# A change to a kernel

A Trainium2 kernel in Tile. Each change is traced through the code before it is run; then its result is given, and at the end why.

## The kernel

This version passes the check below.

~~~python
import math
from contextlib import ExitStack
import numpy as np
import concourse.bass as bass
import concourse.tile as tile
from concourse import mybir
from concourse._compat import with_exitstack
F32 = mybir.dt.float32
F16 = mybir.dt.float16
AF = mybir.ActivationFunctionType
ALU = mybir.AluOpType
AX = mybir.AxisListType
PSUM = bass.MemoryType.PSUM
DRAM = bass.MemoryType.DRAM
H, D, C = 20, 8, 160
S, T, CE = 128, 77, 256
NIP, TT = 4, 73
NG, GH = 7, 3
GW = GH * T
SCALE = 1.0 / math.sqrt(D)
MROW = 96
KST = MROW + H
G = 4
NQ = G * S
TOK = G * T
NSTR = (3,2)
LAG = (10,12)
ACT_K = ()
PSB1 = {"A": 2, "B": 2, "M": 2}
PSB2 = {"A": 3, "B": 2, "M": 3}
def nheads(g):
    return min(GH, H - GH * g)
def tile_off(g, i):
    return 0 if i == 0 else nheads(g) * T - 128
def host_consts():
    kmask = np.zeros((72, GH), np.float32)
    for r in range(72):
        kmask[r, (r % 24) // D] = 1.0
    kind = np.zeros((H, NG, GW), np.float16)
    for h in range(H):
        g, j = divmod(h, GH)
        kind[h, g, j * T:(j + 1) * T] = -1.0
    vmask = np.zeros((128, 2, 2, 24), np.float32)
    vinit = np.zeros((128, NG, 2, 32), np.float32)
    for ty, g in ((0, 0), (1, NG - 1)):
        for i in range(2):
            for p in range(128):
                col = tile_off(g, i) + p
                if i == 1 and col < 128:
                    continue
                j = col // T
                vmask[p, ty, i, j * D:(j + 1) * D] = 1.0
    for g in range(NG):
        ty = 1 if g == NG - 1 else 0
        for i in range(2):
            for j in range(GH):
                jj = j if j < nheads(g) else 0
                vinit[:, g, i, 24 + j] = vmask[:, ty, i, jj * D]
    mv1 = np.zeros((128, H, 86), np.float16)
    mv1[:TT, :, 85] = 1.0
    vipm = np.zeros((80, H), np.float32)
    for n in range(NIP):
        for h in range(H):
            vipm[n * H + h, h] = 1.0
    ident = np.eye(128, dtype=np.float32)
    return {"c_kmask": kmask, "c_kind": kind, "c_vmask": vmask.reshape(128, -1), "c_vinit": vinit.reshape(128, -1),
            "c_mv1": mv1.reshape(128, -1), "c_vipm": vipm, "c_ident": ident, "c_ident16": ident.astype(np.float16)}
@with_exitstack
def xattn_kernel(ctx: ExitStack, tc: tile.TileContext, a: dict, out: bass.AP, layers=(0, 1, 2, 3)):
    nc = tc.nc
    x, ctx_t = a["x"], a["ctx_2048"]
    B = x.shape[0]
    NGRP = B // G
    NBT = min(B, 32)
    NA = B // NBT
    pools = {}
    def pool(name, bufs=1, space=None):
        kw = {"space": space} if space is not None else {}
        return ctx.enter_context(tc.tile_pool(name=name, bufs=bufs, **kw))
    cst = pool("cst")
    dram = pool("dram", 1, DRAM)
    pool_ps = ctx.enter_context(ExitStack())
    psum = pool_ps.enter_context(tc.tile_pool(name="psum0", bufs=2, space=PSUM))
    psb = {"M": 2}
    pro = ctx.enter_context(ExitStack())
    w = pro.enter_context(tc.tile_pool(name="wpro", bufs=2))
    def ps(tag, shape, dt=F32, name="m"):
        return psum.tile(shape, dt, name="ps_" + name, tag=tag, bufs=psb[tag])
    def ct(name, shape, dt=F32):
        return cst.tile(shape, dt, name=name, tag=name)
    ident = ct("ident", [128, 128])
    ident16 = ct("ident16", [128, 128], F16)
    kmask = ct("kmask", [72, GH])
    nc.sync.dma_start(kmask, a["c_kmask"])
    vmask = ct("vmask", [128, 2, 2, 24])
    vipm = ct("vipm", [80, H])
    fmask = ct("fmask", [S, 1])
    nc.sync.dma_start(ident, a["c_ident"])
    nc.sync.dma_start(ident16, a["c_ident16"])
    nc.sync.dma_start(vmask.rearrange("p a b c -> p (a b c)"), a["c_vmask"])
    nc.sync.dma_start(vipm, a["c_vipm"])
    nc.sync.dma_start(fmask, a["fside_S_0"].rearrange("(s o) -> s o", o=1))
    one16 = ct("one16", [128, 16, 1])
    nc.vector.memset(one16, 1.0)
    nc.scalar.preload_act_table_set("natural_log_exp_and_others")
    def load_w(W, transposed):
        kin = W.shape[1] if transposed else W.shape[0]
        nch = (kin + 127) // 128
        dst = w.tile([128, 2, C], F32, name="wld", tag="wld")
        if not transposed:
            for c in range(nch):
                n = min(128, kin - c * 128)
                nc.sync.dma_start(dst[:n, c, :], W[c * 128:c * 128 + n, :])
            return dst
        src = w.tile([128, 2, CE], F32, name="wsrc", tag="wsrc", bufs=1)
        nc.sync.dma_start(src[:, 0, :kin], W[0:128, :])
        nc.sync.dma_start(src[:32, 1, :kin], W[128:160, :])
        for c in range(nch):
            n = min(128, kin - c * 128)
            p_ = ps("M", [128, C])
            nc.tensor.transpose(p_[:n, 0:128], src[:, 0, c * 128:c * 128 + n], ident)
            nc.tensor.transpose(p_[:n, 128:160], src[:32, 1, c * 128:c * 128 + n], ident[:32, :32])
            nc.vector.tensor_copy(dst[:n, c, :], p_[:n])
        return dst
    names = {
        0: ("L0_xattn_to_q_w", "L0_xattn_to_k_w", "L0_xattn_to_v_w", "L0_xattn_to_out_w", "L0_xattn_to_out_b", False),
        1: ("L1_xattn_Wq", "L1_xattn_Wk", "L1_xattn_Wv", "L1_xattn_Wout", "L1_xattn_bout", False),
        2: ("L2_xattn_Wq", "L2_xattn_Wk", "L2_xattn_Wv", "L2_xattn_Wo", "L2_xattn_bo", True),
        3: ("L3_xattn_W_q", "L3_xattn_W_k", "L3_xattn_W_v", "L3_xattn_W_out", "L3_xattn_b_out", False),
    }
    wqh = ct("wqh", [128, 4, NG, 32], F16)
    wql = ct("wql", [128, 4, NG, 32], F16)
    wqr = ct("wqr", [96, 4, NG, 32], F16)
    for t_ in (wqh, wql, wqr):
        nc.gpsimd.memset(t_, 0.0)
    wkh = ct("wkh", [128, 2, 4 * C], F16)
    wkl = ct("wkl", [128, 2, 4 * C], F16)
    wvh = ct("wvh", [128, 2, 4 * C], F16)
    wvl = ct("wvl", [128, 2, 4 * C], F16)
    wo = ct("wo", [128, 3, 2, C])
    nc.gpsimd.memset(wo, 0.0)
    w3 = ct("w3", [128, C])
    w3r = ct("w3r", [128, G, C])
    nc.gpsimd.memset(w3r, 0.0)
    bias3 = ct("bias3", [S, C])
    def padq(t_, l, rows):
        return t_[rows, l, 0:6, 0:24], t_[rows, l, 6, 0:16]
    def gsplit(ap):
        return ap[:, 0:144].rearrange("p (g r) -> p g r", r=24), ap[:, 144:160]
    for l in (3, 0, 1, 2):
        nq, nk, nv, no, nb, tr = names[l]
        dq = load_w(a[nq], tr)
        m0, m1 = gsplit(dq[:, 0, :])
        r0, r1 = gsplit(dq[:32, 1, :])
        for (hi, lo, src_) in ((padq(wqh, l, slice(0, 128)), padq(wql, l, slice(0, 128)), (m0, m1)),):
            for k_ in range(2):
                nc.scalar.copy(hi[k_], src_[k_])
                nc.vector.tensor_tensor(lo[k_], src_[k_], hi[k_], ALU.subtract)
        rh0, rh1 = padq(wqr, l, slice(0, 32)), padq(wqr, l, slice(32, 64))
        rl = padq(wqr, l, slice(64, 96))
        for k_, src_ in enumerate((r0, r1)):
            nc.scalar.copy(rh0[k_], src_)
            nc.scalar.copy(rh1[k_], src_)
            nc.vector.tensor_tensor(rl[k_], src_, rh0[k_], ALU.subtract)
        for nm, hi, lo in ((nk, wkh, wkl), (nv, wvh, wvl)):
            dk = load_w(a[nm], tr)
            sl = slice(l * C, (l + 1) * C)
            nc.scalar.copy(hi[:, :, sl], dk)
            nc.vector.tensor_tensor(lo[:, :, sl], dk, hi[:, :, sl], ALU.subtract)
        if l == 3:
            nc.sync.dma_start(w3, a[no][0:128, :])
            for q_ in range(4):
                nc.sync.dma_start(w3r[32 * q_:32 * q_ + 32, q_, :], a[no][128:160, :])
            nc.sync.dma_start(bias3, a[nb].rearrange("(o c) -> o c", o=1).to_broadcast([S, C]))
        elif not tr:
            for g in range(NG):
                n = nheads(g) * D
                nc.sync.dma_start(wo[32 * (g % 4):32 * (g % 4) + n, l, g // 4, :], a[no][24 * g:24 * g + n, :])
            nc.sync.dma_start(wo[24:25, l, 0, :], a[nb].rearrange("(o c) -> o c", o=1))
        else:
            src = w.tile([128, 2, CE], F32, name="wsrc", tag="wsrc", bufs=1)
            nc.sync.dma_start(src[:, 0, :C], a[no][0:128, :])
            nc.sync.dma_start(src[:32, 1, :C], a[no][128:160, :])
            for g in range(NG):
                n = nheads(g) * D
                p_ = ps("M", [128, C])
                nc.tensor.transpose(p_[:n, 0:128], src[:, 0, 24 * g:24 * g + n], ident)
                nc.tensor.transpose(p_[:n, 128:160], src[:32, 1, 24 * g:24 * g + n], ident[:32, :32])
                nc.vector.tensor_copy(wo[32 * (g % 4):32 * (g % 4) + n, l, g // 4, :], p_[:n])
            nc.sync.dma_start(wo[24:25, l, 0, :], a[nb].rearrange("(o c) -> o c", o=1))
    ipnT = [ct(f"ipnT{i}", [128, 2, NA, 128], F16) for i in range(2)]
    kipd = [dram.tile([C + 8, B, NIP], F16, name=f"kipd{i}", tag=f"kipd{i}") for i in range(2)]
    vipd = dram.tile([NA, NIP, NBT, C], F32, name="vipd", tag="vipd")
    ipT = [w.tile([128, 2, NA, 128], F16, name=f"ipT{i}", bufs=1) for i in range(2)]
    if 3 in layers:
        wkip = load_w(a["L3_xattn_W_k_ip"], False)
        wvip = load_w(a["L3_xattn_W_v_ip"], False)
        wkiph = w.tile([128, 2, C], F16, name="wkiph", bufs=1)
        wkipl = w.tile([128, 2, C], F16, name="wkipl", bufs=1)
        wviph = w.tile([128, 2, C], F16, name="wviph", bufs=1)
        wvipl = w.tile([128, 2, C], F16, name="wvipl", bufs=1)
        for s_, h_, l_ in ((wkip, wkiph, wkipl), (wvip, wviph, wvipl)):
            nc.scalar.copy(h_, s_)
            nc.vector.tensor_tensor(l_, s_, h_, ALU.subtract)
        NT = NIP * NBT
        for i in range(2):
            nc.gpsimd.memset(ipT[i], 0.0)
            nc.gpsimd.memset(ipnT[i], 0.0)
        for ai in range(NA):
            ip = w.tile([128, CE], F32, name="ip", bufs=1)
            for n in range(NIP):
                nc.sync.dma_start(ip[n * NBT:(n + 1) * NBT, :], ctx_t[ai * NBT:(ai + 1) * NBT, TT + n, :])
            sq = w.tile([128, CE], F32, name="ipsq", bufs=1)
            nc.vector.tensor_tensor(sq[:NT], ip[:NT], ip[:NT], ALU.mult)
            ss = w.tile([128, 1], F32, name="ipss", bufs=1)
            nc.vector.tensor_reduce(ss[:NT], sq[:NT], AX.X, ALU.add)
            nc.vector.tensor_scalar(ss[:NT], ss[:NT], 1e-30, None, ALU.max)
            nc.scalar.activation(ss[:NT], ss[:NT], AF.Ln)
            nc.scalar.activation(ss[:NT], ss[:NT], AF.Exp, scale=0.5)
            nc.vector.tensor_scalar(ss[:NT], ss[:NT], 1e-12, None, ALU.max)
            rr = w.tile([128, 1], F32, name="iprr", bufs=1)
            nc.vector.reciprocal(rr[:NT], ss[:NT])
            ipn = w.tile([128, CE], F32, name="ipn", bufs=1)
            nc.vector.tensor_scalar(ipn[:NT], ip[:NT], rr[:NT], None, ALU.mult)
            for src_, dst_ in ((ip, ipT), (ipn, ipnT)):
                h_ = w.tile([128, 2, CE], F16, name="iphl", bufs=1)
                nc.scalar.copy(h_[:NT, 0], src_[:NT])
                nc.vector.tensor_tensor(h_[:NT, 1], src_[:NT], h_[:NT, 0], ALU.subtract)
                for i in range(2):
                    p_ = ps("M", [128, 2, 128], F16)
                    for c in range(2):
                        nc.tensor.transpose(p_[:, c, :NT], h_[:NT, i, c * 128:(c + 1) * 128], ident16[:NT, :NT])
                    nc.vector.tensor_copy(dst_[i][:, :, ai, :NT], p_[:, :, :NT])
        for m0, mn in ((0, 128), (128, 32)):
            p_ = ps("M", [128, NA, 128])
            k_ = 0
            for c in range(2):
                for wt, xt in ((wkiph, ipT[0]), (wkipl, ipT[0]), (wkiph, ipT[1])):
                    nc.tensor.matmul(p_[:mn], wt[:, c, m0:m0 + mn], xt[:, c], start=(k_ == 0), stop=(k_ == 5))
                    k_ += 1
            kh = w.tile([128, NA, NBT, NIP], F16, name="kiph", bufs=1)
            kl = w.tile([128, NA, NBT, NIP], F16, name="kipl", bufs=1)
            for ai in range(NA):
                pv_ = p_[:mn, ai, :NT].rearrange("p (n b) -> p b n", b=NBT)
                nc.scalar.copy(kh[:mn, ai], pv_)
                nc.vector.tensor_tensor(kl[:mn, ai], pv_, kh[:mn, ai], ALU.subtract)
            for i, t_ in enumerate((kh, kl)):
                fl = t_.rearrange("p a b n -> p (a b n)")
                nc.sync.dma_start(kipd[i][m0:m0 + mn].rearrange("r b n -> r (b n)"), fl[:mn])
                if mn == 32:
                    nc.sync.dma_start(kipd[i][C:C + 8].rearrange("r b n -> r (b n)"), fl[0:8])
        for ai in range(NA):
            p_ = ps("M", [128, C])
            k_ = 0
            for c in range(2):
                for wt, xt in ((wviph, ipT[0]), (wvipl, ipT[0]), (wviph, ipT[1])):
                    nc.tensor.matmul(p_, xt[:, c, ai, :], wt[:, c, :], start=(k_ == 0), stop=(k_ == 5))
                    k_ += 1
            vv = w.tile([128, C], F32, name="vipsb", bufs=1)
            nc.vector.tensor_copy(vv[:NT], p_[:NT])
            nc.sync.dma_start(vipd[ai].rearrange("n b c -> (n b) c"), vv[:NT])
    pro.close()
    pool_ps.close()
    kds = [[dram.tile([4 * C + 8, TOK], F16, name=f"kd{i}_{k}", tag=f"kd{i}_{k}") for k in range(2)] for i in range(NGRP)]
    vds = [dram.tile([TOK, 4 * C], F32, name=f"vd{i}", tag=f"vd{i}") for i in range(NGRP)]
    gds = [dram.tile([TT, 2, TOK], F16, name=f"gd{i}", tag=f"gd{i}") for i in range(NGRP)]
    xds = [dram.tile([S, G, C], F32, name=f"xd{i}", tag=f"xd{i}") for i in range(NGRP)]
    def xload(t_, src):
        nc.sync.dma_start(t_, src)
    def do_kv(gi):
        kd, vd = kds[gi], vds[gi]
        b0 = gi * G
        cf = ctx_t[b0:b0 + G].rearrange("b t f -> (b t) f")
        cx = w.tile([128, 3, CE], F32, name="cx", bufs=1)
        nc.sync.dma_start(cx[:, 0:2, :], cf[0:256].rearrange("(k p) f -> p k f", p=128))
        nc.sync.dma_start(cx[:52, 2, :], cf[256:308])
        ch = w.tile([128, 2, 3, CE], F16, name="ch", bufs=1)
        cT = [w.tile([128, 2, TOK], F16, name=f"cT{i}", bufs=1) for i in range(2)]
        for (n, sl) in ((128, slice(0, 2)), (52, slice(2, 3))):
            nc.gpsimd.tensor_copy(ch[:n, 0, sl], cx[:n, sl])
            nc.gpsimd.tensor_tensor(ch[:n, 1, sl], cx[:n, sl], ch[:n, 0, sl], ALU.subtract)
        for i in range(2):
            p_ = ps("M", [128, 2, TOK], F16, name="cT")
            for c in range(2):
                for k_, n in ((0, 128), (1, 128), (2, 52)):
                    nc.tensor.transpose(p_[:, c, k_ * 128:k_ * 128 + n], ch[:n, i, k_, c * 128:(c + 1) * 128], ident16[:n, :n])
            nc.scalar.copy(cT[i], p_)
        yield
        for m in range(5):
            p_ = ps("M", [128, TOK], name="kp")
            k_ = 0
            for c in range(2):
                for wt, xt in ((wkh, cT[0]), (wkl, cT[0]), (wkh, cT[1])):
                    nc.tensor.matmul(p_, wt[:, c, m * 128:(m + 1) * 128], xt[:, c], start=(k_ == 0), stop=(k_ == 5))
                    k_ += 1
            kh = w.tile([128, TOK], F16, name="kh")
            kl = w.tile([128, TOK], F16, name="kl")
            nc.scalar.copy(kh, p_)
            nc.vector.tensor_tensor(kl, p_, kh, ALU.subtract)
            nc.sync.dma_start(kd[0][m * 128:(m + 1) * 128, :], kh)
            nc.sync.dma_start(kd[1][m * 128:(m + 1) * 128, :], kl)
            if m == 4:
                nc.sync.dma_start(kd[0][640:648, :], kh[0:8])
                nc.sync.dma_start(kd[1][640:648, :], kl[0:8])
            yield
        for k_, n in ((0, 128), (1, 128), (2, 52)):
            vs = w.tile([128, 4 * C], F32, name="vs", bufs=1)
            for o0, on in ((0, 480), (480, 160)):
                p_ = ps("M", [128, 480], name="vp")
                i = 0
                for c in range(2):
                    for wt, xt in ((wvh, cT[0]), (wvl, cT[0]), (wvh, cT[1])):
                        nc.tensor.matmul(p_[:n, :on], xt[:, c, k_ * 128:k_ * 128 + n], wt[:, c, o0:o0 + on], start=(i == 0), stop=(i == 5))
                        i += 1
                nc.scalar.copy(vs[:n, o0:o0 + on], p_[:n, :on])
            nc.sync.dma_start(vd[k_ * 128:k_ * 128 + n, :], vs[:n])
            yield
        ai, bb = divmod(b0, NBT)
        p_ = ps("M", [TT, G, T], name="gram")
        for b in range(G):
            for part in range(2):
                k_ = 0
                for c in range(2):
                    for i, j in ((0, 0), (0, 1), (1, 0)):
                        lh = cT[i][:, c, b * T:b * T + TT]
                        if part == 0:
                            nc.tensor.matmul(p_[:, b, 0:TT], lh, cT[j][:, c, b * T:b * T + TT], start=(k_ == 0), stop=(k_ == 5))
                        else:
                            rh = ipnT[j][:, c, ai, :NIP * NBT].rearrange("p (n b) -> p n b", b=NBT)[:, :, bb + b]
                            nc.tensor.matmul(p_[:, b, TT:T], lh, rh, start=(k_ == 0), stop=(k_ == 5))
                        k_ += 1
        gg = w.tile([TT, 2, TOK], F16, name="gg", bufs=1)
        nc.scalar.copy(gg[:, 0], p_.rearrange("p b t -> p (b t)"))
        nc.vector.tensor_tensor(gg[:, 1], p_.rearrange("p b t -> p (b t)"), gg[:, 0], ALU.subtract)
        nc.sync.dma_start(gds[gi], gg)
    def nxt(lst):
        t_ = lst.pop(0)
        lst.append(t_)
        return t_
    def load_kblk(st, gi, l):
        kd, kb = kds[gi], kblks[st]
        nt = T if l < 3 else TT
        kc = w.tile([72, NG, TOK], F16, name="kc", tag="kc", bufs=1)
        for sl_, i in ((0, 0), (1, 1), (2, 0)):
            nc.sync.dma_start(kc[24 * sl_:24 * sl_ + 24], kd[i][l * C:l * C + 168, :].rearrange("(g r) t -> r g t", r=24))
        if l == 3:
            ki = w.tile([72, NG, G, NIP], F16, name="ki", tag=f"ki{st}", bufs=1)
            for sl_, i in ((0, 0), (1, 1), (2, 0)):
                nc.sync.dma_start(ki[24 * sl_:24 * sl_ + 24], kipd[i].rearrange("(g r) b n -> r g b n", r=24)[:, :, gi * G:gi * G + G, :])
        kcv = kc.rearrange("p g (b t) -> p b g t", b=G)
        for j in range(GH):
            ng = NG if j < 2 else NG - 1
            dst, src_, m_ = kb[0:72, :, 0:ng, j * T:j * T + nt], kcv[:, :, 0:ng, 0:nt], kmask[0:72, j:j + 1]
            if j in ACT_K:
                nc.scalar.activation(dst, src_, AF.Copy, scale=m_)
            else:
                nc.vector.tensor_scalar(dst, src_, m_, None, ALU.mult)
            if l == 3:
                nc.vector.tensor_scalar(kb[0:72, :, 0:ng, j * T + TT:(j + 1) * T], ki[:, 0:ng].rearrange("p g b n -> p b g n"), m_, None, ALU.mult)
        return kb
    def load_vblk(st, gi, l):
        vd, vb = vds[gi], vblks[st]
        vdv = vd.rearrange("(b t) c -> t b c", b=G)[:, :, l * C:(l + 1) * C]
        for i in range(2):
            vf = w.tile([128, G, C], F32, name="vf", bufs=2)
            if i == 0:
                nc.sync.dma_start(vf[0:77], vdv[0:77])
                nc.sync.dma_start(vf[77:128], vdv[0:51])
            else:
                nc.sync.dma_start(vf[0:51], vdv[26:77])
                nc.sync.dma_start(vf[51:128], vdv[0:77])
            for b in range(G):
                nc.gpsimd.tensor_tensor(
                    vb[:, b, 0:6, i, 0:24], vf[:, b, 0:144].rearrange("p (g r) -> p g r", r=24),
                    vmask[:, 0:1, i, :].to_broadcast([128, 6, 24]), ALU.mult)
            nc.gpsimd.tensor_tensor(vb[:, :, 6, i, 0:16], vf[:, :, 144:160], vmask[:, 1:2, i, 0:16].to_broadcast([128, G, 16]), ALU.mult)
        return vb
    def do_q(st, xs, l):
        xhl = w.tile([128, G, 352], F16, name="xhl", tag=f"xhl{st}", bufs=1)
        xT = w.tile([128, 3, NQ], F16, name="xT", tag=f"xT{st}", bufs=1)
        pA_ = ps("M", [128, 2, NQ], F16, name="xTa")
        pB_ = ps("M", [96, NQ], F16, name="xTb")
        for b2 in range(0, G, 2):
            bs = slice(b2, b2 + 2)
            nc.scalar.copy(xhl[:, bs, 0:128], xs[:, bs, 0:128])
            nc.scalar.copy(xhl[:, bs, 256:288], xs[:, bs, 128:160])
            nc.gpsimd.tensor_tensor(xhl[:, bs, 128:256], xs[:, bs, 0:128], xhl[:, bs, 0:128], ALU.subtract)
            nc.gpsimd.tensor_tensor(xhl[:, bs, 288:320], xs[:, bs, 128:160], xhl[:, bs, 256:288], ALU.subtract)
            nc.gpsimd.tensor_copy(xhl[:, bs, 320:352], xhl[:, bs, 256:288])
            for b in range(b2, b2 + 2):
                for i in range(2):
                    nc.tensor.transpose(pA_[:, i, b * S:(b + 1) * S], xhl[:, b, i * 128:(i + 1) * 128], ident16)
                nc.tensor.transpose(pB_[:, b * S:(b + 1) * S], xhl[:, b, 256:352], ident16)
        nc.scalar.copy(xT[:, 0:2], pA_)
        nc.vector.tensor_copy(xT[0:96, 2], pB_)
        yield
        qs = qss[st]
        qhl = w.tile([128, 2, 2, NQ], F16, name="qhl", tag=f"qhl{st}", bufs=1)
        for hf in range(2):
            gs = range(4 * hf, min(NG, 4 * hf + 4))
            n = 32 * len(gs)
            pq = ps("M", [128, NQ], name="q")
            for k_, (wt, rows, sl_) in enumerate(((wqh, 128, 0), (wql, 128, 0), (wqh, 128, 1), (wqr, 96, 2))):
                for g in gs:
                    c0 = 32 * (g % 4)
                    nc.tensor.matmul(pq[c0:c0 + 32, :], wt[:rows, l, g, :], xT[:rows, sl_, :], start=(k_ == 0), stop=(k_ == 3))
            nc.scalar.copy(qhl[:n, 0, hf], pq[:n])
            nc.vector.tensor_tensor(qhl[:n, 1, hf], pq[:n], qhl[:n, 0, hf], ALU.subtract)
        for gb in range(4):
            nh = 2 if gb < 3 else 1
            for slot, t_ in ((0, 0), (1, 0), (2, 1)):
                if nh == 2:
                    nc.sync.dma_start(qs[24 * slot:24 * slot + 24, gb:gb + 5:4, :], qhl[32 * gb:32 * gb + 24, t_, :, :])
                else:
                    nc.sync.dma_start(qs[24 * slot:24 * slot + 24, gb, :], qhl[32 * gb:32 * gb + 24, t_, 0, :])
        yield
    def do_max(st, qs, kb, l, ipS=None):
        nt = T if l < 3 else TT
        for b2 in range(0, G, 2):
            m16 = w.tile([128, 2, H], F16, name="m16", tag=f"m16{st}", bufs=2)
            for b in range(b2, b2 + 2):
                for i in range(4):
                    gs = range(2 * i, min(NG, 2 * i + 2))
                    nh = sum(nheads(g) for g in gs)
                    pa = ps("A", [128, 2 * GW], name="A")
                    for k_, g in enumerate(gs):
                        wd = nheads(g) * T
                        nc.tensor.matmul(pa[:, k_ * GW:k_ * GW + wd], qs[0:96, g, b * S:(b + 1) * S], kb[0:96, b, g, 0:wd], start=True, stop=True)
                    v = pa[:, 0:nh * T].rearrange("p (h t) -> p h t", t=T)
                    nc.vector.tensor_reduce(m16[:, b - b2, 6 * i:6 * i + nh], v[:, :, 0:nt], AX.X, ALU.max)
                    if ipS is not None:
                        nc.scalar.copy(ipS[:, b, 6 * i:6 * i + nh, :], v[:, :, TT:T])
                if b % 2 == 0:
                    yield
            pm = ps("M", [H, 2, S], F16, name="mT")
            for k_ in range(2):
                nc.tensor.transpose(pm[:, k_, :], m16[:, k_, :], ident16)
            mT = w.tile([H, 2 * S], F16, name="mT", tag=f"mT{st}", bufs=2)
            nc.scalar.copy(mT, pm.rearrange("p b s -> p (b s)"))
            nc.sync.dma_start(qs[MROW:KST, :, b2 * S:(b2 + 2) * S], mT[:, None, :].to_broadcast([H, NG, 2 * S]))
            yield
    def do_layer(st, gi, l, xs, xn):
        kb = load_kblk(st, gi, l)
        vb = load_vblk(st, gi, l)
        yield
        yield from do_q(st, xs, l)
        qs = qss[st]
        yield from do_max(st, qs, kb, l)
        pv = None
        for b in range(G):
            if b % 2 == 0:
                pv = nxt(pvs)
                at = w.tile([128, 2, 2, S], F32, name="at", tag=f"at{st}", bufs=1)
            for hf in range(2):
                gs = list(range(4 * hf, min(NG, 4 * hf + 4)))
                for i in range(2):
                    pb = ps("B", [128, 4, S], name="B")
                    for k_, g in enumerate(gs):
                        o = tile_off(g, i)
                        nc.tensor.matmul(pb[:, k_, :], kb[0:KST, b, g, o:o + 128], qs[0:KST, g, b * S:(b + 1) * S], start=True, stop=True)
                    P = w.tile([128, 4, S], F32, name="P", tag=f"P{st}", bufs=2)
                    nc.scalar.activation(P[:, 0:len(gs)], pb[:, 0:len(gs)], AF.Exp, scale=SCALE)
                    for k_, g in enumerate(gs):
                        c0 = 32 * (g % 4)
                        nc.tensor.matmul(pv[c0:c0 + 27, b % 2, hf, :], vb[:, b, g, i, 0:27], P[:, k_, :], start=(i == 0), stop=(i == 1))
            yield
            if b % 2 == 1:
                t1 = w.tile([128, 512], F32, name="t1", tag=f"t1{st}", bufs=1)
                nc.vector.transpose(t1, pv.rearrange("p b h s -> p (b h s)"))
                rd = w.tile([128, 16, 3], F32, name="rd", tag=f"rd{st}", bufs=2)
                tv = t1.rearrange("p (k r) -> p k r", r=32)
                nc.vector.reciprocal(rd, tv[:, :, 24:27])
                tn_ = tv[:, :, 0:24].rearrange("p k (j d) -> p k j d", d=D)
                nc.gpsimd.tensor_tensor(tn_, tn_, rd[:, :, :, None].to_broadcast([128, 16, 3, D]), ALU.mult)
                nc.vector.tensor_copy(tv[:, :, 24:25], one16)
                nc.vector.transpose(at.rearrange("p b h s -> p (b h s)"), t1)
                po = ps("M", [128, 2, C], name="out")
                for k_ in range(2):
                    nc.tensor.matmul(po[:, k_, :], at[:, k_, 0, :], wo[:, l, 0, :], start=True, stop=False)
                    nc.tensor.matmul(po[:, k_, :], at[0:96, k_, 1, :], wo[0:96, l, 1, :], start=False, stop=True)
                nc.vector.tensor_tensor(xn[:, b - 1:b + 1], po, xs[:, b - 1:b + 1], ALU.add)
                yield
    def do_layer3(st, gi, xs):
        b0 = gi * G
        ai, bb = divmod(b0, NBT)
        kb = load_kblk(st, gi, 3)
        vd = vds[gi]
        v3 = w.tile([TT, G, C], F32, name="v3", tag=f"v3{st}", bufs=1)
        nc.sync.dma_start(v3, vd.rearrange("(b t) c -> t b c", b=G)[0:TT, :, 3 * C:4 * C])
        vip = w.tile([80, G, C], F32, name="vip", tag=f"vip{st}", bufs=1)
        gg = w.tile([TT, 2, TOK], F16, name="gg", tag=f"gg{st}", bufs=1)
        nc.sync.dma_start(gg, gds[gi])
        gh, gl = (gg[:, i].rearrange("p (b t) -> p b t", b=G) for i in range(2))
        for n in range(NIP):
            srcd = vipd[ai, n, bb:bb + G, :]
            nc.sync.dma_start(vip[n * H:(n + 1) * H], srcd[None].to_broadcast([H, G, C]))
        for b in range(G):
            vv = vip[:, b].rearrange("p (h d) -> p h d", d=D)
            nc.gpsimd.tensor_tensor(vv, vv, vipm[:, :, None].to_broadcast([80, H, D]), ALU.mult)
        ipS = w.tile([128, G, H, NIP], F32, name="ipS", tag=f"ipS{st}", bufs=1)
        yield
        yield from do_q(st, xs, 3)
        qs = qss[st]
        yield from do_max(st, qs, kb, 3, ipS)
        sm = w.tile([128, G, H, 13], F32, name="sm", tag=f"sm{st}", bufs=1)
        nsq = w.tile([128, G, H], F32, name="nsq", tag=f"nsq{st}", bufs=1)
        for b in range(G):
            nc.gpsimd.tensor_tensor(xs[:, b], xs[:, b], bias3, ALU.add)
        for b in range(G):
            mh, ml = nxt(mvs)
            nc.vector.tensor_copy(mh[0:TT, :, 0:T], gh[:, b:b + 1, :].to_broadcast([TT, H, T]))
            nc.vector.tensor_copy(ml[0:TT, :, 0:T], gl[:, b:b + 1, :].to_broadcast([TT, H, T]))
            vv = v3[:, b].rearrange("p (h d) -> p h d", d=D)
            nc.gpsimd.tensor_copy(mh[0:TT, :, 77:85], vv)
            nc.gpsimd.tensor_tensor(ml[0:TT, :, 77:85], vv, mh[0:TT, :, 77:85], ALU.subtract)
            ph, pl = nxt(phl)
            PA = w.tile([128, H, TT], F32, name="PA", bufs=2)
            for i in range(4):
                gs = range(2 * i, min(NG, 2 * i + 2))
                nh = sum(nheads(g) for g in gs)
                pa = ps("A", [128, 2 * GW], name="A2")
                for k_, g in enumerate(gs):
                    wd = nheads(g) * T
                    nc.tensor.matmul(pa[:, k_ * GW:k_ * GW + wd], qs[0:KST, g, b * S:(b + 1) * S], kb[0:KST, b, g, 0:wd], start=True, stop=True)
                v = pa[:, 0:nh * T].rearrange("p (h t) -> p h t", t=T)
                nc.scalar.activation(PA[:, 6 * i:6 * i + nh, :], v[:, :, 0:TT], AF.Exp, scale=SCALE)
            yield
            for i in range(5):
                pb = ps("B", [TT, 4, S], name="B3")
                for k_ in range(4):
                    g, j = divmod(4 * i + k_, GH)
                    nc.tensor.matmul(pb[:, k_, :], kb[0:KST, b, g, j * T:j * T + TT], qs[0:KST, g, b * S:(b + 1) * S], start=True, stop=True)
                P = w.tile([TT, 4, S], F32, name="P3", bufs=2)
                nc.scalar.activation(P, pb, AF.Exp, scale=SCALE)
                hsl = slice(4 * i, 4 * i + 4)
                nc.scalar.copy(ph[0:TT, hsl], P)
                nc.gpsimd.tensor_tensor(pl[0:TT, hsl], P, ph[0:TT, hsl], ALU.subtract)
            yield
            for i in range(4):
                pk = ps("A", [128, 5, 86], name="K")
                for k_ in range(5):
                    h = 5 * i + k_
                    nc.tensor.matmul(pk[:, k_, :], ph[:, h, :], mh[:, h, :], start=True, stop=False)
                    nc.tensor.matmul(pk[:, k_, :], ph[:, h, :], ml[:, h, :], start=False, stop=False)
                    nc.tensor.matmul(pk[:, k_, :], pl[:, h, :], mh[:, h, :], start=False, stop=True)
                hsl = slice(5 * i, 5 * i + 5)
                tmp = w.tile([128, TT], F16, name="tmp", bufs=2)
                for k_ in range(5):
                    h = 5 * i + k_
                    nc.vector.scalar_tensor_tensor(tmp, pk[:, k_, 0:TT], 1.0, PA[:, h, :], ALU.mult, ALU.mult, accum_out=nsq[:, b, h:h + 1])
                nc.scalar.copy(sm[:, b, hsl, :], pk[:, :, TT:86])
            yield
        den = sm[:, :, :, 12]
        nrm = w.tile([128, G, H], F32, name="nrm", tag=f"nrm{st}", bufs=1)
        nc.vector.tensor_scalar(nsq, nsq, 1e-30, None, ALU.max)
        nc.scalar.activation(nrm, nsq, AF.Ln)
        nc.scalar.activation(nrm, nrm, AF.Exp, scale=0.5)
        nc.vector.scalar_tensor_tensor(nrm, den, 1e-12, nrm, ALU.mult, ALU.max)
        r2 = w.tile([128, G, H], F32, name="r2", tag=f"r2{st}", bufs=1)
        nc.vector.reciprocal(r2, nrm)
        u = w.tile([128, G, NIP, H], F32, name="u", tag=f"u{st}", bufs=1)
        mx = w.tile([128, G, H], F32, name="mx", tag=f"mx{st}", bufs=1)
        for b in range(G):
            nc.vector.tensor_tensor(u[:, b].rearrange("p n h -> p h n"), sm[:, b, :, 0:4], r2[:, b, :, None].to_broadcast([128, H, NIP]), ALU.mult)
            nc.vector.scalar_tensor_tensor(u[:, b].rearrange("p n h -> p h n"), ipS[:, b], 2.0 * SCALE, u[:, b].rearrange("p n h -> p h n"), ALU.mult, ALU.add)
            nc.vector.tensor_reduce(mx[:, b], u[:, b].rearrange("p n h -> p h n"), AX.X, ALU.max)
            nc.vector.tensor_tensor(u[:, b], u[:, b], mx[:, b:b + 1, :].to_broadcast([128, NIP, H]), ALU.subtract)
        nc.scalar.activation(u, u, AF.Exp, scale=0.5)
        sm2 = w.tile([128, G, H], F32, name="sm2", tag=f"sm2{st}", bufs=1)
        for b in range(G):
            nc.vector.tensor_reduce(sm2[:, b], u[:, b].rearrange("p n h -> p h n"), AX.X, ALU.add)
        rs = w.tile([128, G, H], F32, name="rs", tag=f"rs{st}", bufs=1)
        nc.vector.reciprocal(rs, sm2)
        nc.vector.tensor_scalar(rs, rs, fmask, None, ALU.mult)
        rdn = w.tile([128, G, H], F32, name="rdn", tag=f"rdn{st}", bufs=1)
        nc.vector.reciprocal(rdn, den)
        tn = w.tile([128, G, H, D], F32, name="tn", tag=f"tn{st}", bufs=1)
        for b in range(G):
            nc.vector.tensor_tensor(u[:, b], u[:, b], rs[:, b:b + 1, :].to_broadcast([128, NIP, H]), ALU.mult)
            nc.vector.tensor_tensor(tn[:, b], sm[:, b, :, 4:12], rdn[:, b, :, None].to_broadcast([128, H, D]), ALU.mult)
        yield
        pp = ps("M", [80, G, S], name="pT")
        for b in range(G):
            nc.tensor.transpose(pp[:, b, :], u[:, b].rearrange("p n h -> p (n h)"), ident)
        pT = w.tile([80, G, S], F32, name="pT", tag=f"pT{st}", bufs=1)
        nc.scalar.copy(pT, pp)
        t0 = ps("M", [128, G, S], name="t0")
        t1 = ps("M", [128, S], name="t1")
        for b in range(G):
            tb = tn[:, b].rearrange("p h d -> p (h d)")
            nc.tensor.matmul(t0[:, b, :], tb[:, 0:128], ident, start=True, stop=False)
            nc.tensor.matmul(t0[:, b, :], vip[:, b, 0:128], pT[:, b, :], start=False, stop=True)
        for b in range(G):
            tb = tn[:, b].rearrange("p h d -> p (h d)")
            nc.tensor.matmul(t1[32 * b:32 * b + 32, :], tb[:, 128:160], ident, start=True, stop=False)
        for b in range(G):
            nc.tensor.matmul(t1[32 * b:32 * b + 32, :], vip[:, b, 128:160], pT[:, b, :], start=False, stop=True)
        at0 = w.tile([128, G, S], F32, name="at0", tag=f"at0{st}", bufs=1)
        at1 = w.tile([128, S], F32, name="at1", tag=f"at1{st}", bufs=1)
        nc.scalar.copy(at0, t0)
        nc.vector.tensor_copy(at1, t1)
        yield
        for b2 in range(0, G, 2):
            po = ps("M", [128, 2, C], name="out")
            for k_ in range(2):
                b = b2 + k_
                nc.tensor.matmul(po[:, k_, :], at0[:, b, :], w3, start=True, stop=False)
                nc.tensor.matmul(po[:, k_, :], at1, w3r[:, b, :], start=False, stop=True)
            nc.vector.tensor_tensor(xs[:, b2:b2 + 2], po, xs[:, b2:b2 + 2], ALU.add)
        nc.sync.dma_start(out[gi * G:(gi + 1) * G].rearrange("b s c -> s b c"), xs)
        yield
    def run(gens, lag):
        live = list(gens)
        step = 0
        while any(s_ is not None for s_ in live):
            for st, s_ in enumerate(live):
                if s_ is None or step < lag * st:
                    continue
                try:
                    next(s_)
                except StopIteration:
                    live[st] = None
            step += 1
    def const_tiles(n, with_v):
        for i in range(n):
            kb = w.tile([128, G, NG, GW], F16, name=f"kb{i}", bufs=1)
            for b in range(G):
                (nc.gpsimd if b % 2 else nc.vector).memset(kb[:, b], 0.0)
                nc.sync.dma_start(kb[MROW:KST, b], a["c_kind"])
            kblks.append(kb)
            q_ = w.tile([128, NG, NQ], F16, name=f"qs{i}", bufs=1)
            nc.gpsimd.memset(q_, 0.0)
            qss.append(q_)
            if with_v:
                vb = w.tile([128, G, NG, 2, 32], F32, name=f"vb{i}", bufs=1)
                for b in range(G):
                    nc.sync.dma_start(vb[:, b].rearrange("p a b c -> p (a b c)"), a["c_vinit"])
                vblks.append(vb)
    kblks, vblks, qss, pvs = [], [], [], []
    with ExitStack() as p1:
        w = p1.enter_context(tc.tile_pool(name="w1", bufs=2))
        psum = p1.enter_context(tc.tile_pool(name="psum1", bufs=2, space=PSUM))
        psb = PSB1
        NS = min(NSTR[0], NGRP)
        const_tiles(NS, True)
        for i in range(2):
            p_ = psum.tile([128, 2, 2, S], F32, name=f"pv{i}", bufs=1)
            nc.vector.memset(p_, 1.0)
            pvs.append(p_)
        def stream1(st):
            for gi in range(st, NGRP, NS):
                yield from do_kv(gi)
                xs = w.tile([128, G, C], F32, name="xs", tag=f"xs{st}", bufs=2)
                nc.sync.dma_start(xs, x[gi * G:(gi + 1) * G].rearrange("b s c -> s b c"))
                for l in layers:
                    if l < 3:
                        xn = w.tile([128, G, C], F32, name="xs", tag=f"xs{st}", bufs=2)
                        yield from do_layer(st, gi, l, xs, xn)
                        xs = xn
                if 3 in layers:
                    nc.sync.dma_start(xds[gi], xs)
                else:
                    nc.sync.dma_start(out[gi * G:(gi + 1) * G].rearrange("b s c -> s b c"), xs)
        run([stream1(st) for st in range(NS)], LAG[0])
    kblks, qss, mvs, phl = [], [], [], []
    with ExitStack() as p2:
        w = p2.enter_context(tc.tile_pool(name="w2", bufs=2))
        psum = p2.enter_context(tc.tile_pool(name="psum2", bufs=2, space=PSUM))
        psb = PSB2
        NS2 = min(NSTR[1], NGRP) if 3 in layers else 0
        const_tiles(NS2, False)
        for i in range(2):
            ph = w.tile([128, H, S], F16, name=f"ph{i}", bufs=1)
            pl = w.tile([128, H, S], F16, name=f"pl{i}", bufs=1)
            nc.gpsimd.memset(ph, 0.0)
            nc.gpsimd.memset(pl, 0.0)
            phl.append((ph, pl))
            mh = w.tile([128, H, 86], F16, name=f"mh{i}", bufs=1)
            ml = w.tile([128, H, 86], F16, name=f"ml{i}", bufs=1)
            nc.sync.dma_start(mh.rearrange("p a b -> p (a b)"), a["c_mv1"])
            nc.gpsimd.memset(ml, 0.0)
            mvs.append((mh, ml))
        def stream2(st):
            for gi in range(st, NGRP, NS2):
                xs = w.tile([128, G, C], F32, name="xs", tag=f"xs{st}", bufs=2)
                nc.sync.dma_start(xs, xds[gi])
                yield from do_layer3(st, gi, xs)
        run([stream2(st) for st in range(NS2)], LAG[1])
_INS = ["x", "ctx_2048", "fside_S_0",
        "L0_xattn_to_q_w", "L0_xattn_to_k_w", "L0_xattn_to_v_w", "L0_xattn_to_out_w", "L0_xattn_to_out_b",
        "L1_xattn_Wq", "L1_xattn_Wk", "L1_xattn_Wv", "L1_xattn_Wout", "L1_xattn_bout",
        "L2_xattn_Wq", "L2_xattn_Wk", "L2_xattn_Wv", "L2_xattn_Wo", "L2_xattn_bo",
        "L3_xattn_W_q", "L3_xattn_W_k", "L3_xattn_W_v", "L3_xattn_W_k_ip", "L3_xattn_W_v_ip", "L3_xattn_W_out", "L3_xattn_b_out"]
def kernel(**inputs):
    import concourse.bacc as _bacc
    from concourse.bass_utils import run_bass_kernel_spmd as _run
    nc = _bacc.Bacc("TRN2", target_bir_lowering=False, num_devices=1)
    arrays, args = {}, {}
    feed = {n: np.ascontiguousarray(inputs[n]) for n in _INS}
    feed.update(host_consts())
    for name, v in feed.items():
        arrays[f"in_{name}"] = v
        args[name] = nc.dram_tensor(f"in_{name}", v.shape, mybir.dt.from_np(v.dtype), kind="ExternalInput").ap()
    o = nc.dram_tensor("out_0", tuple(feed["x"].shape), F32, kind="ExternalOutput").ap()
    with tile.TileContext(nc) as tc:
        xattn_kernel(tc, args, o)
    r = _run(nc, [arrays], core_ids=[0])
    return r.results[0]["out_0"]
~~~

## The check

Each version is built for the chip and then run in the instruction-level simulator with its race detector on. The run must end, and the outputs must be finite and agree with the reference within bounds. A version can fail by a data race, a semaphore race, a deadlock, NaN or inf, wrong values, a read of memory that it has not written, or a refusal by the build. The simulator fills memory that was never written with NaN and refuses most reads of bytes that still belong to an earlier tile. Tile gives a tile its slot at its first write; tiles of one tag take their slots in the order in which the code first writes them, while other ready work may be reordered; a deadlock over slots is found when the kernel is built.

## Change 1, to the kernel above

~~~diff
--- before.py
+++ after.py
@@ -24,7 +24,7 @@
 NQ = G * S
 TOK = G * T
 NSTR = (3,2)
-LAG = (10,12)
+LAG = (6,6)
 ACT_K = ()
 PSB1 = {"A": 2, "B": 2, "M": 2}
 PSB2 = {"A": 3, "B": 2, "M": 3}
~~~

### Trace

1. One hunk: `LAG = (10,12)` becomes `LAG = (6,6)`.
   - `LAG[0]` feeds `run` over `stream1`: stream st starts at step 6·st instead of 10·st.
   - `LAG[1]` does the same for `stream2`.
   - No shape changes. Program order changes between streams, and with it every object they share: tags `cx`, `ch`, `cT0`, `cT1`, `kh`, `kl`, `vs`, `gg`, `kc`, `vf`, PSUM tags A, B and M, the rotating `pvs`, and in phase two `mvs`, `phl`, `PA`, `P3`, `tmp`.

2. Segment count for one group.
   - `do_kv` yields once after the `cT` copies, five times in `for m in range(5)`, and three times in the `vs` loop. Offsets are 0 (transposes, `cT`), 1–5 (`kp`) and 6–8 (`vp`). The gram code has no yield before it returns, so it runs at offset 9 together with the first layer's loads.
   - `do_layer` has 1 + 2 + 4 + 6 = 13 yields. A group is 9 + 39 = 48 steps.

3. Does `pvs` (two PSUM tiles, three streams) get overwritten before its transpose?
   - A tile is taken at `pv = nxt(pvs)`, filled over two steps and transposed on the third. The takes fall at local offsets 16, 19, 29, 32, 42 and 45.
   - With lag 6: stream 0 at 16, 19; stream 1 at 22, 25; stream 2 at 28, 31; stream 0 at 29, 32; stream 1 at 35, 38; stream 2 at 41, 44; stream 0 at 42, 45.
   - Middle trip: take 28 uses tile 0 through step 30, take 29 uses tile 1 through 31, take 31 reuses tile 0, and take 32 reuses tile 1. Each reuse follows the transpose. Last trip: 41, 42, 44 and 45 have the same spacing, and stream 1 returns only at 48.
   - At most two streams hold one at a time. `nc.vector.transpose(t1, pv...)` closes it.

4. Do phase two's `mvs` and `phl` collide?
   - `mh, ml = nxt(mvs)` and `ph, pl = nxt(phl)` are held for three steps, and a stream takes again only after three. For a two-back tile still to be live, one stream would have to take twice inside the other's three-step hold, and its second take is at least three steps later.
   - `PA` with `bufs=2` has the same three-step life and the same two holders. No collision.

5. How long does `cT` live? `cT = [w.tile([128, 2, TOK], F16, name=f"cT{i}", bufs=1) for i in range(2)]` gives one slot per name, and `w` is common to all streams.
   - It is written at offset 0 by `nc.scalar.copy(cT[i], p_)`.
   - The matmuls of `kp` and `vp` read it at offsets 1–8. The gram reads it last at offset 9: `lh = cT[i][:, c, b * T:b * T + TT]`.
   - With lag 10, stream 1's offset 0 is step 10, just after stream 0's last read at step 9. With lag 6 it is step 6.

6. Step 6 by hand, stream 0 first, since `run` enumerates `live` in order.
   - Stream 0, offset 6: two `vp` tiles of tag M for `k_ = 0`. These can finish.
   - Stream 1, offset 0: `cx` and `ch` take slots whose old readers (the split and the transposes) were all at stream 0's offset 0, so these proceed.
   - For i = 0 the transposes write an M tile, then the copy wants `cT0`. That slot belongs to stream 0's `cT0` until its reads at steps 7, 8 and 9 are done. The copy waits, and the M tile stays held.
   - For i = 1 the transposes take another M tile, and its copy waits likewise for `cT1`.

7. Can stream 0's later reads run first, by reordering? At steps 7 and 8 they write `ps("M", [128, 480], name="vp")`, and at step 9 `ps("M", [TT, G, T], name="gram")`.
   - `PSB1 = {"A": 2, "B": 2, "M": 2}` gives M two slots. Tiles of one tag are first written in code order, so step 7's `vp` comes after stream 1's two transpose tiles, which hold both slots.
   - The cycle: stream 1's M tiles wait for the copies into `cT0`/`cT1`; the copies wait for stream 0's release of `cT`; that release waits for the `vp` and gram matmuls; those wait for an M slot.
   - Reordering other ready work cannot break it, since no other instruction frees either M slot. The finding stands.

8. Does it need a particular batch? It needs NGRP ≥ 2, so that `NS = min(NSTR[0], NGRP)` is at least 2. The batch size is not printed, but three streams with NGRP = B/4 imply several groups. Stream 2 would meet the same cycle at step 12 against stream 1, whose gram is at step 15.

9. Weighing. The rotating buffers of steps 3 and 4 hold. The slot cycle of step 7 rests on tag order and slot counts, not timing, so it is met on every schedule. It should be found while the kernel is built, before any value exists, so the forecast is a deadlock.

Verdict before the run: it deadlocks (chance of passing: 3 in 100).

### Result

The version deadlocked.

~~~text
DeadlockException: Deadlock detected!
Tile cT0_680 (needed by I-693, InstTensorCopy from kernel.py::287) is waiting for a slot of tag 'cT0' (without tag= or offset=, a tile's tag is its name) of pool 'w1' (bufs=1); all of that tag's slots are held by cT0_569.
Tile ps_vp_703 (needed by I-704, InstMatmult from kernel.py::313) is waiting for a slot of tag 'M' of pool 'psum1' (bufs=2); all of that tag's slots are held by ps_cT_686, ps_cT_694.
Tile cT1_681 (needed by I-701, InstTensorCopy from kernel.py::287) is waiting for a slot of tag 'cT1' (without tag= or offset=, a tile's tag is its name) of pool 'w1' (bufs=1); all of that tag's slots are held by cT1_570.
Tile cx_4345 (needed by I-4346, InstDMACopy from kernel.py::275) is waiting for a slot of tag 'cx' (without tag= or offset=, a tile's tag is its name) of pool 'w1' (bufs=1); all of that tag's slots are held by cx_3896.
Tile ch_3899 (needed by I-3902, InstTensorCopy from kernel.py::280) is waiting for a slot of tag 'ch' (without tag= or offset=, a tile's tag is its name) of pool 'w1' (bufs=1); all of that tag's slots are held by ch_996.
If the tiles on a line above must be live at the same time, raise bufs= for their tag or give some of them another tag.
  line 705, in kernel: with tile.TileContext(nc) as tc:
~~~

## Trying a fix

Steps 5 to 7 found this: `cT0_680` and `cT1_681` wait for `cT0_569` and `cT1_570`, while `ps_vp_703` waits for both M slots, held by `ps_cT_686` and `ps_cT_694`. A second slot per `cT` name lets the copies run.

~~~diff
--- before.py
+++ after.py
@@ -276,5 +276,5 @@
         nc.sync.dma_start(cx[:52, 2, :], cf[256:308])
         ch = w.tile([128, 2, 3, CE], F16, name="ch", bufs=1)
-        cT = [w.tile([128, 2, TOK], F16, name=f"cT{i}", bufs=1) for i in range(2)]
+        cT = [w.tile([128, 2, TOK], F16, name=f"cT{i}", bufs=2) for i in range(2)]
         for (n, sl) in ((128, slice(0, 2)), (52, slice(2, 3))):
             nc.gpsimd.tensor_copy(ch[:n, 0, sl], cx[:n, sl])
~~~

At lag 6 the `cT` spans are steps 0–9, 6–15 and 12–21, so at most two overlap and two slots suffice. Other shared slots open and close within a step, except `PA`, which has two holders, and the rotating `pvs`, `mvs` and `phl` of steps 3 and 4. The added 2496 padded bytes bring SBUF to about 212288 per partition at `NA` = 4, the most that one PSUM bank allows, against about 212,800 usable. The narrow space margin is the main risk. Chance of passing: 88 in 100.

The patched version passed the check.

The pass confirms that two slots per `cT` name break the cycle with both lags kept at 6, and that the added space fits. It does not confirm the byte total, since the batch size is not printed, and the patched version was not run on a chip. The patch cures the fault for the check. It gives up SBUF space only, with no overlap and no part of the change lost.

## Why change 1 failed

The deciding rule is the slot order stated in the check: tiles of one tag are first written in code order, so a later `vp` tile cannot pass the transposes that hold both M slots. Before the change, the lag of 10 protected these lines: stream 1's copies came at step 10, after the gram of stream 0 at step 9, the last reader of `cT`.

On a chip. The build stops while the instructions are being ordered, so no program exists and nothing reaches a chip.

The trace in hindsight. Step 7 decided the case, and the message bears it out. The counts that it rests on hold: 9 yields in `do_kv`, `cT` last read at offset 9, and two slots for tag M.

Step 8 inferred several groups from three streams. That does not follow, because `NS = min(NSTR[0], NGRP)` makes the 3 in `NSTR` only a cap, and the batch size is not printed. The message settles that at least two streams were being built, since a second `cT0` is wanted while an earlier one still has reads to come. The clearances for `pvs`, `mvs` and `phl` in steps 3 and 4 could not be tested by the first run, because the build stopped. The patched version keeps both lags at 6 and passed, which agrees with them.

To carry over. When a change alters the stagger between generators that share tile slots, count for each shared tag how many spans from first write to last read overlap at the new lag, and compare that with its slots. Where a writer must wait, check whether the tiles that its wait keeps held fill a tag that an older reader still needs.
